# A change to a kernel

A Trainium2 kernel in raw Bass. Each change is traced through the code before it is run; then its result is given, and at the end why.

## The inputs

From the reference program:

~~~python
kernel_name = 'mk_macaron_d1_jaxref_r8_dc1da6'
~~~

The reference program's inputs, by name, type and shape:

~~~text
L0_attn_x: float32 [16, 256, 128]
L0_attn_Wq: float32 [128, 1024]
L0_attn_Wk: float32 [128, 1024]
L0_attn_Wv: float32 [128, 1024]
L0_attn_Wo: float32 [1024, 128]
L0_ffn_Wr: float32 [128, 8]
L0_ffn_br: float32 [8]
L0_ffn_W1: float32 [8, 128, 512]
L0_ffn_b1: float32 [8, 512]
L0_ffn_W2: float32 [8, 512, 128]
L0_ffn_b2: float32 [8, 128]
~~~

## The kernel

This version passes the check below. Parts that the changes do not touch are left out, as marked.

~~~python
from contextlib import ExitStack
import concourse.bass as bass
from concourse import mybir
F32 = mybir.dt.float32
F32R = mybir.dt.float32r
I32 = mybir.dt.int32
U32 = mybir.dt.uint32
ALU = mybir.AluOpType
ACT = mybir.ActivationFunctionType
AX = mybir.AxisListType
P = 128
BATCH, SEQ, D = 16, 256, 128
HEADS, HEAD = 16, 64
EXPERTS, DFF = 8, 512
TILES = BATCH * SEQ // P
QT = SEQ // P
PARTS = 2
PT = TILES // PARTS
NGP = PT + EXPERTS
NG = PARTS * NGP
# ... lines 21 to 24 left out
ROW = 4
RING = 4
C_ID, C_LOW, C_ONE = 0, P, 2 * P
C_ROPE = 3 * P
# ... lines 29 to 35 stand in the diff
    c = np.zeros((P, C_ALL), f)
    c[:, C_ID:C_ID + P] = np.eye(P, dtype=f)
    c[:, C_LOW:C_LOW + P] = np.triu(np.ones((P, P), f), 1)
    c[:, C_ONE:C_ONE + P] = 1
    pos = np.arange(SEQ, dtype=f)
    i = np.arange(HEAD // 2, dtype=f)
    cos, sin = [], []
    for s in (1.0, 4.0, 16.0):
        freq = f(1.0) / np.power(f(10000.0 * s), f(2.0) * i / f(HEAD), dtype=f)
        ang = pos[:, None] * freq[None, :]
        cos.append(np.cos(ang))
        sin.append(np.sin(ang))
    cos = np.mean(np.stack(cos), 0, dtype=f)
    sin = np.mean(np.stack(sin), 0, dtype=f)
    scale = f(HEAD) ** f(-0.5)
    for n, (a, b) in enumerate(((cos, cos), (sin, -sin))):
        t = np.concatenate([a, b], 1).reshape(QT, P, HEAD).transpose(1, 0, 2).reshape(P, QT * HEAD)
        at = C_ROPE + n * QT * HEAD
        c[:, at:at + QT * HEAD] = t * scale
        c[:, at + 2 * QT * HEAD:at + 3 * QT * HEAD] = t
# ... lines 56 to 66 stand in the diff
            return ctx.enter_context(nc.sbuf_tensor(name, shape, dt))
        def sem(name):
            return ctx.enter_context(nc.semaphore(name))
# ... lines 70 to 76 stand in the diff
        b1_col = sb("b1_col", [P, EXPERTS * FC])
# ... lines 78 to 84 stand in the diff
        w_lo = sb("w_lo", [P, 6, 512], F32R)
        Wo = sb("Wo", [P, HEADS // 2, D])
        stats = sb("stats", [P, TILES, 6])
        mv = sb("mv", [P, TILES, 2])
        ln = sb("ln", [P, 6, TILES])
        rstd = ln[:, 5, :]
# ... lines 91 to 114 stand in the diff
        V = sb("V", [P, 2, QT, 512])
        negmax = sb("negmax", [P, 2, QT])
        total = sb("total", [P, 2, QT])
        recip = sb("recip", [P, 2, QT])
        E = sb("E", [P, 4, QT, SEQ])
        W1_raw = (E[:, :, :, :].rearrange("p r t s -> p (r t s)"), V[:, :, :, :].rearrange("p h t s -> p (h t s)"))
        W1_HALF = EXPERTS * DFF // 2
        ET = sb("ET", [P, 2, QT * SEQ])
        OT = shared[:, :].rearrange("p (j s) -> p j s", j=HEADS // 2)
        ident = con[:, C_ID:C_ID + P]
        lower = con[:, C_LOW:C_LOW + P]
        ones_sq = con[:, C_ONE:C_ONE + P]
        def table(kind, which, tt):
            at = C_ROPE + ((2 * kind + which) * QT + tt) * HEAD
            return con[:, at:at + HEAD]
        x_in = [sem(f"x_in{n}") for n in range(4)]
        con_in = sem("con_in")
# ... lines 132 to 134 left out
        const_set = sem("const_set")
        zero_fill = sem("zero_fill")
# ... lines 137 to 140 left out
        w_lo_set = sem("w_lo_set")
# ... lines 142 to 152 left out
        def ffn_sems(n):
# ... lines 154 to 166 left out
            s.scattered = [sem(f"f{n}_scattered{k}") for k in range(PARTS)]
            s.xg_in = [sem(f"f{n}_xg_in{r}") for r in range(RING)]
            s.xt_mm = sem(f"f{n}_xt_mm")
# ... lines 170 to 173 left out
            s.ht_mm = sem(f"f{n}_ht_mm")
            s.ht_out = sem(f"f{n}_ht_out")
            s.y_mm = sem(f"f{n}_y_mm")
            s.y_out = sem(f"f{n}_y_out")
# ... lines 178 to 183 stand in the diff
        ln2_var = sem("ln2_var")
        ln2_sqrt = sem("ln2_sqrt")
        xn_set = sem("xn_set")
        xT_mm = sem("xT_mm")
# ... lines 188 to 193 left out
        turn_mm = sem("turn_mm")
# ... lines 195 to 204 left out
        pv_mm = sem("pv_mm")
        ot_set = sem("ot_set")
        wo_mm = sem("wo_mm")
        wo_added = sem("wo_added")
# ... lines 209 to 234 stand in the diff
                        store(part, q * RING + (r - behind), r)
            for j in range(NG - behind, NG):
                store(PARTS - 1, j, j % RING)
        def ffn_tensor(pe, s, n):
            for part in range(PARTS):
                if part == 0 and n == 1:
                    continue
                for g in range(part * PT // ROW, (part + 1) * PT // ROW):
                    turn_rows(pe, s, g)
                    if g == 0:
                        pe.wait_ge(small_in, 16 * 4)
                        pe.transpose(bank[5][:, 0:EXPERTS * FC], b1_rows[:, :],
                                     con[0:EXPERTS * FC, C_ID:C_ID + EXPERTS * FC]).then_inc(b1_turned, 1)
                    if g > part * PT // ROW:
                        logits(pe, s, g - 1)
                logits(pe, s, (part + 1) * PT // ROW - 1)
                rank(pe, s, part)
            def turn_x(j, r, q):
# ... lines 253 to 259 stand in the diff
            def expert(r):
                return pe.snap(experts[r % RING], min_val=0, max_val=EXPERTS - 1)
            def slot(q, r, w1=True, th=True, tx=True, w2=True, ahead=True):
                j, p = q * RING + r, r % 2
                if w1:
                    e = expert(r)
                    pe.wait_ge(s.xt_lo_out, j + 1)
                    if not (isinstance(j, int) and j < 2):
                        pe.wait_ge(s.h_out, j - 1)
                    for a, (xs, ws) in enumerate(((XT_hi, W1_hi), (XT_hi, W1_lo), (XT_lo, W1_hi))):
                        mm = pe.matmul(bank[1 + p][:, :], xs[:, p, :], ws[:, bass.ds(e * DFF, DFF)],
                                       start=(a == 0), stop=(a == 2))
                    mm.then_inc(s.h_mm, 1)
                    if ahead:
                        load_expert(q, r + 1)
                if th:
                    pe.wait_ge(s.h_out, j)
                    if not (isinstance(j, int) and j < 3):
                        pe.wait_ge(s.ht_out, j - 2)
                    for c in range(FC):
                        mm = pe.transpose(bank[3 + (1 - p)][:, c * P:(c + 1) * P],
                                          Hs[:, 1 - p, c * P:(c + 1) * P], ident)
                    mm.then_inc(s.ht_mm, 1)
                if tx:
                    turn_x(j + 2, (r + 2) % RING, q + (r + 2) // RING)
                if w2:
                    e2 = expert(r - 2)
                    pe.wait_ge(s.ht_out, j - 1)
                    if not (isinstance(j, int) and j < 4):
                        pe.wait_ge(s.y_out, j - 3)
                    for c in range(FC):
                        mm = pe.matmul(bank[5 + p][:, 0:D], HT[:, p, c, :],
                                       W2[:, bass.ds(e2 * (FC * D) + c * D, D)],
                                       start=(c == 0), stop=(c == FC - 1))
                    mm.then_inc(s.y_mm, 1)
            pe.wait_ge(s.routed, PARTS)
# ... lines 296 to 303 left out
            with pe.Fori(1, NG // RING - 1) as q:
                for r in range(RING):
                    slot(q, r)
            for r in range(RING):
                slot(NG // RING - 1, r, tx=r < 2, ahead=r < RING - 1)
            slot(NG // RING, 0, w1=False, tx=False)
            slot(NG // RING, 1, w1=False, th=False, tx=False)
        def turn_rows(pe, s, g):
            pe.wait_ge(s.normed, ROW * (g + 1))
# ... lines 313 to 319 stand in the diff
            cols = slice(part * PT * EXPERTS, (part + 1) * PT * EXPERTS)
            pe.matmul(bank[3][:, cols], lower, R[:, 3, cols], start=True, stop=True)
            pe.matmul(bank[4][:, cols], ones_sq, R[:, 3, cols], start=True, stop=True).then_inc(s.ranked, 1)
        def logits(pe, s, g):
            pe.wait_ge(s.turned_out, g + 1)
            for k in range(ROW):
                t = g * ROW + k
                mm = pe.matmul(bank[LOGIT_BANK][:, t * EXPERTS:(t + 1) * EXPERTS], XNT[:, g % 2, k * P:(k + 1) * P],
                               Wr[:, :], start=True, stop=True)
            mm.then_inc(s.logits, 1)
# ... lines 330 to 334 left out
        def turned_out(act, s, g):
# ... lines 336 to 338 left out
            act.activation(XNT[:, g % 2, :], bank[g % 2][:, :], ACT.Copy).then_inc(s.turned_out, 1)
        def ffn_scalar(act, s, n):
# ... lines 341 to 360 left out
            def copy_x(j, p):
                act.wait_ge(s.xt_mm, j + 1)
                if not (isinstance(j, int) and j < 2):
                    act.wait_ge(s.h_mm, j - 1)
                act.activation(XT_hi[:, p, :], bank[X_BANK[p]][:, 0:P], ACT.Copy).then_inc(s.xt_hi_out, 1)
            def slot(j, p, xt=True):
# ... lines 367 to 369 left out
                act.activation(Hs[:, p, :], bank[1 + p][:, :], ACT.Copy).then_inc(s.h_out, 1)
# ... lines 371 to 382 left out
            slot(NG - 3, 1)
            slot(NG - 2, 0, xt=False)
            slot(NG - 1, 1, xt=False)
        def norm_stats(dve, sl, s_var, s_sqrt, count):
            link(dve, dve.tensor_scalar(ln[:, 0, sl], mv[:, sl, 1], EPS, None, ALU.add))
# ... lines 388 to 393 left out
            link(dve, dve.reciprocal(rstd[:, sl], ln[:, 3, sl]))
        def row_stats(dve, part):
            for t in range(part * PT, (part + 1) * PT):
                if t % 8 == 0:
                    dve.wait_ge(x_in[t // 8], 16)
                ins = dve.bn_stats(stats[:, t, :], X[:, t, :])
            link(dve, ins)
        def aggregate(dve, tiles):
            for t in tiles:
                ins = dve.bn_aggr(mv[:, t, :], stats[:, t, :])
# ... lines 404 to 410 stand in the diff
            dve.wait_ge(w1_hi_set, 2)
            for k in range(2):
                cols = slice(k * W1_HALF, (k + 1) * W1_HALF)
                dve.tensor_tensor(W1_lo[:, cols], W1_raw[k], W1_hi[:, cols].bitcast(F32), ALU.subtract
                                  ).then_inc(w1_lo_set, 1)
        def ffn_vector(dve, s, n):
            if n == 0:
                for part in range(PARTS):
# ... lines 419 to 425 left out
            else:
                dve.wait_ge(wo_added, BATCH)
                for t in range(TILES - QT, TILES):
                    ins = dve.bn_stats(stats[:, t, :], X[:, t, :])
                link(dve, ins)
                aggregate(dve, range(TILES - QT, TILES))
# ... lines 432 to 436 left out
        def route(dve, s, n, part):
            if n == 0 and part == 0:
                dve.wait_ge(b1_turned, 1)
                dve.tensor_copy(b1_col[:, :], bank[5][:, 0:EXPERTS * FC]).then_inc(b1_set, 1)
                dve.wait_ge(b1_set, 1)
                dve.wait_ge(con_in, 16)
                dve.wait_ge(small_in, 16 * 4)
            def te(ap):
                return ap.rearrange("p (t e) -> p t e", e=EXPERTS)
            def et(ap):
                return ap.rearrange("p (e t) -> p e t", t=PT)
            def by_tile(v):
                return v.unsqueeze(2).to_broadcast([P, PT, EXPERTS])
            full = [P, PT, EXPERTS]
            desc = con[:, C_DESC:C_DESC + EXPERTS].unsqueeze(1).to_broadcast(full)
            sl = of_part(part)
            cols = slice(part * PT * EXPERTS, (part + 1) * PT * EXPERTS)
            lg, sh, cand, oh, ex, cnt, inc, exc = (R[:, k, cols] for k in range(8))
            mx, cm, se = (small[:, k, sl] for k in range(3))
            n_of, n_tiles, upto, before, adj = (small[:, k, part * PT:part * PT + EXPERTS] for k in range(3, 8))
            place_f, gate = small[:, 8, sl], small[:, 9, sl]
            dve.wait_ge(s.logits, (part + 1) * PT // ROW)
            link(dve, dve.tensor_tensor(te(lg), te(bank[LOGIT_BANK][:, cols]),
                                        br_all[:, :].unsqueeze(1).to_broadcast(full), ALU.add))
            link(dve, dve.tensor_reduce(mx, te(lg), AX.X, ALU.max))
            dve.tensor_tensor(te(sh), te(lg), by_tile(mx), ALU.subtract).then_inc(s.shifted, 1)
            link(dve, dve.tensor_tensor(te(cand), te(lg), by_tile(mx), ALU.is_equal))
            link(dve, dve.tensor_tensor(te(cand), te(cand), desc, ALU.mult))
            link(dve, dve.tensor_reduce(cm, te(cand), AX.X, ALU.max))
# ... lines 466 to 472 stand in the diff
            thr = con[:, C_THR:C_THR + PT].unsqueeze(1).to_broadcast([P, EXPERTS, PT])
            link(dve, dve.tensor_tensor(et(cand), n_of.unsqueeze(2).to_broadcast([P, EXPERTS, PT]), thr, ALU.is_gt))
            link(dve, dve.tensor_reduce(n_tiles, et(cand), AX.X, ALU.add))
            link(dve, dve.tensor_tensor_scan(upto, ones[:, 0:EXPERTS], n_tiles, 0.0, ALU.mult, ALU.add))
# ... lines 477 to 479 left out
            link(dve, dve.tensor_tensor(et(inc), et(exc), adj.unsqueeze(2).to_broadcast([P, EXPERTS, PT]), ALU.add))
            link(dve, dve.tensor_tensor(te(cand), te(bank[3][:, cols]),
                                        et(inc).rearrange("p e t -> p t e"), ALU.add))
            link(dve, dve.tensor_tensor(cand, cand, oh, ALU.mult))
            link(dve, dve.tensor_reduce(place_f, te(cand), AX.X, ALU.add))
            dve.tensor_copy(place[:, sl], place_f).then_inc(s.placed, 1)
            tiles = slice(part * NGP, (part + 1) * NGP)
            le = [P, NGP, EXPERTS - 1]
            link(dve, dve.tensor_tensor(first_le[:, part, :, :], upto[:, 0:EXPERTS - 1].unsqueeze(1).to_broadcast(le),
                                        con[:, C_TIX:C_TIX + NGP].unsqueeze(2).to_broadcast(le), ALU.is_le))
            link(dve, dve.tensor_reduce(expert_f[:, tiles], first_le[:, part, :, :], AX.X, ALU.add))
            dve.tensor_copy(expert_of[:, tiles], expert_f[:, tiles]).then_inc(s.routed, 1)
            dve.wait_ge(s.exped, part + 1)
            link(dve, dve.tensor_reduce(se, te(ex), AX.X, ALU.add))
            link(dve, dve.reciprocal(gate, se))
# ... lines 495 to 501 stand in the diff
            dve.wait_ge(s.routed, PARTS)
            experts = [dve.alloc_register(f"dve_f{n}_expert{r}") for r in range(RING)]
            def load_expert(q, r):
                dve.reg_load(experts[r % RING], expert_of[0:1, bass.ds(q * RING + r, 1)])
            def expert(r):
                return dve.snap(experts[r % RING], min_val=0, max_val=EXPERTS - 1)
            def relu(q, r, ahead=True):
# ... lines 509 to 511 left out
                if not (isinstance(j, int) and j < 2):
                    dve.wait_ge(s.y_mm, j - 1)
                for c in range(FC):
                    ins = dve.tensor_scalar(HT[:, p, c, :], bank[3 + p][:, c * P:(c + 1) * P],
                                            b1_col[:, bass.ds(e * FC + c, 1)], 0.0, ALU.add, ALU.max)
# ... lines 517 to 532 stand in the diff
            load_expert(0, 0)
            for j in range(3):
                x_lo(j, j)
            for j in range(RING):
                relu(0, j)
                x_lo(j + 3, j + 3)
                if j >= 1:
# ... lines 540 to 579 stand in the diff
                pool.wait_ge(w_hi_set, 1)
# ... lines 581 to 598 stand in the diff
        FIRST_QK_BANK = (4, 5, 6)
        ACT_PROBS = (0, 8, 10)
        REST_AT = 1 + PT // 4
        V_AT = ((4, 5), (6, 7))
        PROB_LAG, TURN_LAG, PV_LAG = 2, 3, 4
        def behind(b, h, lag):
            return (b - 1, h - lag + HEADS) if h < lag else (b, h - lag)
        def pe_turn_x(pe, b, first=False):
# ... lines 607 to 609 left out
            for t in range(QT):
                mm = pe.transpose(bank[TX_BANK][:, t * P:(t + 1) * P], xn[:, t, :], ident)
            mm.then_inc(xT_mm, 1)
        def pe_project(pe, tau, half, m):
            kind, t = m // QT, m % QT
            bk = m % 2
            n = tau if isinstance(tau, int) else tau[0]
            if m == 0:
                pe.wait_ge(xT_lo_set, (tau - half) // 2 + 1 if isinstance(tau, int) else tau[1] + 1)
# ... lines 619 to 625 left out
            for a, (xs, ws) in enumerate(((xT_hi, w_hi), (xT_hi, w_lo), (xT_lo, w_hi))):
                mm = pe.matmul(bank[bk][:, :], xs[:, t * P:(t + 1) * P], ws[:, 2 * kind + half, :],
                               start=(a == 0), stop=(a == 2))
            mm.then_inc(proj_mm, 1)
        def pe_turn_qk(pe, n, half, j, wo_before=None, at=QK_BANK):
# ... lines 631 to 636 left out
            for kind in range(2):
                for t in range(QT):
                    mm = pe.transpose(bank[at][:, (kind * QT + t) * P:(kind * QT + t + 1) * P],
                                      rot[:, kind, t, j * P:(j + 1) * P], ident)
            mm.then_inc(turn_mm, 1)
        def pe_scores(pe, b, h, first=False):
# ... lines 643 to 650 left out
            for t in range(QT):
                for a, (x1, x2) in enumerate(((0, 0), (0, 1), (1, 0))):
                    mm = pe.matmul(bank[2 + h % 2][:, t * SEQ:(t + 1) * SEQ], q[x1][:, t * P:(t + 1) * P], k[x2],
                                   start=(a == 0), stop=(a == 2))
            mm.then_inc(score_mm, 1)
        def pe_turn_e(pe, b, h, first=False):
# ... lines 657 to 663 left out
            for kt in range(QT):
                for t in range(QT):
                    mm = pe.transpose(bank[4 + h % 2][:, kt * SEQ + t * P:kt * SEQ + (t + 1) * P],
                                      E[:, h % 4, t, kt * P:(kt + 1) * P], ident)
            mm.then_inc(et_mm, 1)
        def pe_pv(pe, b, h, first=False):
# ... lines 670 to 676 left out
            for kt in range(QT):
                mm = pe.matmul(bank[7][at:at + HEAD, 0:SEQ], V[:, half, kt, i * HEAD:(i + 1) * HEAD],
                               ET[:, h % 2, kt * SEQ:(kt + 1) * SEQ], start=(kt == 0), stop=(kt == QT - 1))
            mm.then_inc(pv_mm, 1)
        def pe_wo(pe, b, b_prev, last=False):
# ... lines 682 to 684 left out
            for t in range(QT):
                for j in range(HEADS // 2):
                    mm = pe.matmul(bank[LAST_WO_BANK if last else WO_BANK][:, t * D:(t + 1) * D], OT[:, j, t * P:(t + 1) * P], Wo[:, j, :],
                                   start=(j == 0), stop=(j == HEADS // 2 - 1))
            mm.then_inc(wo_mm, 1)
        def pe_batch(pe, b, first=False, last=False):
            for half in range(2):
# ... lines 692 to 695 left out
                for i in range(HALF):
# ... lines 697 to 710 left out
                    if last and half == 1 and i >= HALF - PT // ROW:
                        g = i - (HALF - PT // ROW)
                        if g == 0:
                            pe.wait_ge(v_set, 2 * 2 * BATCH)
                            pe.wait_ge(qk_lo_set, 4 * 2 * BATCH)
# ... lines 716 to 720 left out
        def attention_tensor(pe):
            pe.wait_ge(w_lo_set, 1)
# ... lines 723 to 739 left out
        def act_hi(act, n, half, j, at=QK_BANK):
            act.wait_ge(turn_mm, 4 * n + j + 1)
            act.activation(qk_hi[:, half, j, :, :], bank[at][:, :].rearrange("p (k s) -> p k s", k=2),
                           ACT.Copy).then_inc(qk_hi_set, 1)
        def act_v(act, n, half, t):
            act.wait_ge(proj_mm, 6 * n + 5 + t)
            act.activation(V[:, half, t, :], bank[t % 2][:, :], ACT.Copy).then_inc(v_set, 1)
        def act_x_hi(act, b):
            act.wait_ge(xT_mm, b + 1)
            act.activation(xT_hi[:, :], bank[TX_BANK][:, 0:SEQ], ACT.Copy).then_inc(xT_hi_set, 1)
        def act_ot(act, b, j, first=False):
# ... lines 751 to 753 left out
            act.activation(OT[:, j, :], bank[7][:, 0:SEQ], ACT.Copy).then_inc(ot_set, 1)
        def act_et(act, b, h, first=False):
# ... lines 756 to 758 left out
            act.activation(ET[:, h % 2, :], bank[4 + h % 2][:, :], ACT.Copy).then_inc(et_set, 1)
        def act_exp(act, b, h, first=False):
# ... lines 761 to 772 left out
        def act_batch(act, b, first=False, last=False):
# ... lines 774 to 822 left out
        def dve_xn(dve, b, first=False):
# ... lines 824 to 835 left out
        def dve_rope(dve, n, half, m, first=False):
# ... lines 837 to 845 left out
            dve.tensor_tensor(rot_w[:, pb, :].rearrange("p (h j d) -> p h j d", j=2, h=HALF)[:, :, ::-1, :],
                              src.rearrange("p (h j d) -> p h j d", j=2, h=HALF),
                              table(kind, 1, t).rearrange("p (j d) -> p j d", j=2).unsqueeze(1)
                              .to_broadcast([P, HALF, 2, HEAD // 2]), ALU.mult).then_inc(rope_w, 1)
        def dve_lo(dve, n, half, j, at=QK_BANK):
# ... lines 851 to 853 left out
        def dve_max(dve, b, h):
            dve.wait_ge(score_mm, HEADS * b + h + 1)
            dve.tensor_reduce(negmax[:, h % 2, :], bank[2 + h % 2][:, :].rearrange("p (t s) -> p t s", t=QT),
                              AX.X, ALU.max, negate=True).then_inc(max_set, 1)
# ... lines 858 to 866 left out
        def dve_wo(dve, b, last=False):
# ... lines 868 to 871 left out
        def dve_measure(dve, b):
            dve.wait_ge(wo_added, b + 1)
            for t in range(QT):
                row = bass.ds(b * QT + t, 1)
                dve.bn_stats(stats[:, row, :].squeeze(1), X[:, row, :].squeeze(1)).then_inc(ffn[1].measured, 1)
        def dve_batch(dve, b, first=False, last=False, rest=False):
            for half in range(2):
# ... lines 879 to 881 left out
                for i in range(HALF):
# ... lines 883 to 887 left out
                    if not (first and h < PROB_LAG):
                        dve_prob(dve, *behind(b, h, PROB_LAG))
# ... lines 890 to 894 left out
                    if half == 0 and i == 4 and not last:
# ... lines 896 to 898 left out
                    if half == 0 and i == 6 and not last:
                        dve_x_lo(dve, b + 1)
                    if half == 0 and i == 7 and not first:
                        dve_measure(dve, b - 1)
                    if last and half == 1 and i == 1:
# ... lines 904 to 911 stand in the diff
                        t = PT + (b - 1) * 4 + (i - 4)
                        add_back(dve, ffn[0], t)
                        dve.wait_ge(ffn[0].added, t + 1)
                        dve.bn_stats(stats[:, bass.ds(t, 1), :].squeeze(1),
                                     X[:, bass.ds(t, 1), :].squeeze(1)).then_inc(ffn[0].measured, 1)
        def attention_vector(dve):
# ... lines 918 to 924 left out
            for g in range(PT // ROW, TILES // ROW):
                dve.wait_ge(ffn[0].gathered[g], 16 * ROW)
            with dve.Fori(1, REST_AT) as b:
                dve_batch(dve, b, rest=True)
            dve.wait_ge(ffn[0].measured, TILES)
            aggregate(dve, range(PT - RING, TILES))
            norm_stats(dve, slice(PT - RING, TILES), ln2_var, ln2_sqrt, 2)
            with dve.Fori(REST_AT, BATCH - 1) as b:
                dve_batch(dve, b)
            dve_batch(dve, BATCH - 1, last=True)
            for h in range(HEADS - PROB_LAG, HEADS):
                dve_prob(dve, BATCH - 1, h)
            dve.wait_ge(ffn[1].measured, TILES - QT)
            route(dve, ffn[1], 1, 0)
            aggregate(dve, range(PT, TILES - QT))
            dve_wo(dve, BATCH - 1, last=True)
            dve.wait_ge(wo_added, BATCH)
        def pool_rot(pool, n, m):
            pool.wait_ge(rope_w, 4 * n + m + 1)
            if m == 0 and not (isinstance(n, int) and n == 0):
                pool.wait_ge(turn_mm, 4 * n)
# ... lines 946 to 952 stand in the diff
            for n in range(1, 3):
                for m in range(4):
                    pool_rot(pool, n, m)
                for t in range(PT + (n - 1) * PT // 2, PT + n * PT // 2):
                    gather(pool, ffn[0], t)
# ... lines 958 to 963 stand in the diff
                             w1[k * EXPERTS // 2:(k + 1) * EXPERTS // 2].rearrange("e p f -> p e f")).then_inc(w1_in, 16)
        @block.sync
        def _(sp):
            sp.dma_start(con[:, :], consts).then_inc(con_in, 16)
            for g in range(4):
                sp.dma_start(X[:, 8 * g:8 * g + 8, :], x_t[:, 8 * g:8 * g + 8, :]).then_inc(x_in[g], 16)
            sp.dma_start(Wr[:, :], wr).then_inc(small_in, 16)
            sp.dma_start(br_all[:, :], br.rearrange("(a e) -> a e", a=1).to_broadcast([P, EXPERTS])).then_inc(small_in, 16)
# ... lines 972 to 981 stand in the diff
            for k, w in enumerate((wq, wk, wv)):
# ... lines 983 to 992 stand in the diff
            sp.wait_ge(out_done, 16 * (TILES // ROW))
        @block.tensor
        def _(pe):
            pe.wait_ge(con_in, 16)
            ffn_tensor(pe, ffn[0], 0)
            attention_tensor(pe)
            ffn_tensor(pe, ffn[1], 1)
        @block.scalar
        def _(act):
            ffn_scalar(act, ffn[0], 0)
            attention_scalar(act)
# ... lines 1004 to 1017 stand in the diff
            ffn_gpsimd(pool, ffn[0], 0)
            attention_gpsimd(pool)
            ffn_gpsimd(pool, ffn[1], 1)
def even_odd(w):
    return w.reshape(D, HEADS, HEAD // 2, 2).transpose(0, 1, 3, 2).reshape(D, HEADS * HEAD)
def kernel(L0_attn_x, L0_attn_Wq, L0_attn_Wk, L0_attn_Wv, L0_attn_Wo, L0_ffn_Wr, L0_ffn_br, L0_ffn_W1, L0_ffn_b1,
           L0_ffn_W2, L0_ffn_b2):
    import numpy as np
    import concourse.bacc as bacc
    from concourse.bass_utils import run_bass_kernel_spmd
    arrays = {
        "x": np.asarray(L0_attn_x), "wq": even_odd(np.asarray(L0_attn_Wq)), "wk": even_odd(np.asarray(L0_attn_Wk)),
        "wv": np.asarray(L0_attn_Wv), "wo": np.asarray(L0_attn_Wo), "wr": np.asarray(L0_ffn_Wr),
        "br": np.asarray(L0_ffn_br), "w1": np.asarray(L0_ffn_W1), "b1": np.asarray(L0_ffn_b1),
        "w2": np.asarray(L0_ffn_W2), "b2": np.asarray(L0_ffn_b2), "consts": constants(),
    }
    arrays = {f"in_{name}": np.ascontiguousarray(a) for name, a in arrays.items()}
    nc = bacc.Bacc("TRN2", target_bir_lowering=False, num_devices=1)
    args = [nc.dram_tensor(name, a.shape, mybir.dt.from_np(a.dtype), kind="ExternalInput").ap()
            for name, a in arrays.items()]
    out = nc.dram_tensor("out_0", (BATCH, SEQ, D), F32, kind="ExternalOutput").ap()
# ... lines 1039 to 1041 left out
~~~

## The check

Each version is built for the chip and then run in the instruction-level simulator with its race detector on. The run must end, and the outputs must be finite and agree with the reference within bounds. A version can fail by a data race, a semaphore race, a deadlock, NaN or inf, wrong values, a read of memory that it has not written, or a refusal by the build. The simulator fills memory that was never written with NaN and refuses most reads of bytes that still belong to an earlier tile. The race detector takes semaphore waits and drains, with what follows from them, as order. Queue order serves between TensorE's matmuls and transposes, except in the row-tile case below; on another engine it does not order a compute instruction's write after an earlier compute instruction's read, whatever the distance. It also counts as data races, when nothing orders them, two engines on one PSUM bank and 32-partition quadrant, reads included; two matmuls from different row tiles of one tiling mode into one bank and quadrant; and two Pool instructions in which different Q7 cores both read or both write the same 16 partitions, the cores being counted from each operand's start partition. A wait on an engine's compute instruction covers its earlier compute instructions. Most reads of SBUF or PSUM bytes last written under another tensor's name are refused, padding included.

## Change 1, to the kernel above

~~~diff
--- before.py
+++ after.py
@@ -29,7 +29,8 @@
 C_DESC = C_ROPE + 4 * QT * HEAD
 C_THR = C_DESC + EXPERTS
 C_TIX = C_THR + PT
-C_ALL = C_TIX + NGP
+C_TOKEN = C_TIX + NGP
+C_ALL = C_TOKEN + PT + 1
 def constants():
     import numpy as np
     f = np.float32
@@ -56,11 +57,14 @@
     c[:, C_DESC:C_DESC + EXPERTS] = np.arange(EXPERTS, 0, -1)
     c[:, C_THR:C_THR + PT] = P * np.arange(PT)
     c[:, C_TIX:C_TIX + NGP] = np.arange(NGP)
+    c[:, C_TOKEN:C_TOKEN + PT + 1] = P * np.arange(PT + 1)[None, :] + np.arange(P)[:, None]
     return c
 def macaron_kernel(nc, x, wq, wk, wv, wo, wr, br, w1, b1, w2, b2, consts, out):
     x_t = x.rearrange("b (n p) d -> p (b n) d", p=P)
     out_t = out.rearrange("b (n p) d -> p (b n) d", p=P)
-    grouped_x = [nc.dram_tensor(f"grouped_x{k}", [NGP * P, D], F32).ap() for k in range(PARTS)]
+    WIDTH = (D, D + 1)
+    grouped_x = [nc.dram_tensor(f"grouped_x{k}", [NGP * P, WIDTH[k]], F32).ap() for k in range(PARTS)]
+    results = nc.dram_tensor("results", [(PT + 1) * P, D], F32).ap()
     grouped_y = [nc.dram_tensor(f"grouped_y{k}", [NGP * P, D], F32).ap() for k in range(PARTS)]
     with ExitStack() as ctx:
         def sb(name, shape, dt=F32):
@@ -70,7 +74,7 @@
         bank = [ctx.enter_context(nc.psum_tensor(f"bank{n}", [P, 512], F32)) for n in range(8)]
         con = sb("con", [P, C_ALL])
         X = sb("X", [P, TILES, D])
-        XN = sb("XN", [P, TILES, D])
+        XN = sb("XN", [P, TILES, D + 1])
         W1_hi = sb("W1_hi", [P, EXPERTS * DFF], F32R)
         W2 = sb("W2", [P, EXPERTS * FC * D])
         b1_rows = sb("b1_rows", [EXPERTS * FC, P])
@@ -78,7 +82,7 @@
         b2_all = sb("b2_all", [P, EXPERTS * D])
         Wr = sb("Wr", [P, EXPERTS])
         br_all = sb("br_all", [P, EXPERTS])
-        zero = sb("zero", [P, D])
+        blank = sb("blank", [P, D + 1])
         ones = sb("ones", [P, PT * EXPERTS])
         w_raw = sb("w_raw", [P, 6, 512])
         w_hi = sb("w_hi", [P, 6, 512], F32R)
@@ -91,24 +95,26 @@
         XNT = sb("XNT", [P, 2, ROW * P])
         R = sb("R", [P, 8, TILES * EXPERTS])
         small = sb("small", [P, 12, TILES])
-        first_le = sb("first_le", [P, PARTS, NGP, EXPERTS - 1])
         expert_f = sb("expert_f", [P, NG])
         expert_of = sb("expert_of", [P, NG], I32)
         place = sb("place", [P, TILES], U32)
         half_gate = sb("half_gate", [P, TILES])
-        XG = sb("XG", [P, RING, D])
+        XG = sb("XG", [P, RING, D + 1])
+        token = sb("token", [P, NGP + 1], U32)
         XT_hi = sb("XT_hi", [P, 2, P], F32R)
         XT_lo = sb("XT_lo", [P, 2, P], F32R)
         shared = sb("shared", [P, 4 * DFF])
         Hs = shared[:, 0:2 * DFF].rearrange("p (r f) -> p r f", r=2)
         HT = shared[:, 2 * DFF:4 * DFF].rearrange("p (r c t) -> p r c t", r=2, c=FC)
         Y = sb("Y", [P, RING, D])
+        first_le = Y[:, :, :].rearrange("p r d -> p (r d)")[:, 0:PARTS * NGP * (EXPERTS - 1)].rearrange(
+            "p (k n e) -> p k n e", k=PARTS, e=EXPERTS - 1)
         xn = sb("xn", [P, QT, D])
         xT_hi = sb("xT_hi", [P, SEQ], F32R)
         xT_lo = sb("xT_lo", [P, SEQ], F32R)
         rot_u = sb("rot_u", [P, 2, 512])
         rot_w = sb("rot_w", [P, 2, 512])
-        rot = XN[:, 0:2 * QT * 4, :].rearrange("p (k t c) d -> p k t (c d)", k=2, t=QT)
+        rot = w_raw[:, 0:2 * QT, :].rearrange("p (k t) c -> p k t c", k=2)
         qk_hi = sb("qk_hi", [P, 2, PAIRS, 2, SEQ], F32R)
         qk_lo = sb("qk_lo", [P, 2, PAIRS, 2, SEQ], F32R)
         W1_lo = qk_hi[:, :, :, :, :].rearrange("p h j k s -> p (h j k s)")
@@ -178,6 +184,8 @@
             s.y_stored = [sem(f"f{n}_y_stored{r}") for r in range(RING)]
             s.gathered = [sem(f"f{n}_gathered{r}") for r in range(TILES // ROW)]
             s.added = sem(f"f{n}_added")
+            s.token_set = sem(f"f{n}_token_set")
+            s.y_sent = [sem(f"f{n}_y_sent{r}") for r in range(RING)]
             s.measured = sem(f"f{n}_measured")
             return s
         ffn = [ffn_sems(0), ffn_sems(1)]
@@ -209,26 +217,27 @@
         attn_done = wo_added
         block = ctx.enter_context(nc.Block())
         LOGIT_BANK, X_BANK = 6, (0, 7)
-        def ffn_load_store(sp, s):
+        def ffn_load_store(sp, s, n):
             def load(part, j, r, free):
-                if free is not None:
+                if n == 1 and part == 1 and not (isinstance(j, int) and j < NGP + RING - 1):
+                    sp.wait_ge(s.token_set, free - (NGP - 1))
+                elif free is not None:
                     sp.wait_ge(s.xt_mm, free)
-                sp.dma_start(XG[:, r, :], grouped_x[part][bass.ds((j - part * NGP) * P, P), :]).then_inc(s.xg_in[r], 16)
+                sp.dma_start(XG[:, r, 0:WIDTH[part]], grouped_x[part][bass.ds((j - part * NGP) * P, P), :]
+                             ).then_inc(s.xg_in[r], 16)
             def store(part, j, r):
+                if n == 1 and part == 1:
+                    return
                 sp.wait_ge(s.y_out, j + 1)
                 sp.dma_start(grouped_y[part][bass.ds((j - part * NGP) * P, P), :], Y[:, r, :]).then_inc(s.y_stored[r], 16)
             behind = 2 * RING
             for part in range(PARTS):
                 sp.wait_ge(s.scattered[part], 16 * PT)
+                for j in range(part * NGP, part * NGP + behind):
+                    load(part, j, j % RING, j - RING + 1 if j >= RING else None)
+                    if part == 1:
+                        store(0, j - behind, j % RING)
                 first = part * NGP // RING
-                if part == 0:
-                    for j in range(behind):
-                        load(0, j, j % RING, j - RING + 1 if j >= RING else None)
-                else:
-                    with sp.Fori(first, first + behind // RING) as q:
-                        for r in range(RING):
-                            load(part, q * RING + r, r, q * RING + (r - RING + 1))
-                            store(part - 1, q * RING + (r - behind), r)
                 with sp.Fori(first + behind // RING, first + NGP // RING) as q:
                     for r in range(RING):
                         load(part, q * RING + r, r, q * RING + (r - RING + 1))
@@ -253,7 +262,7 @@
                 pe.wait_ge(s.xg_in[r], (q + 1) * 16)
                 if not (isinstance(j, int) and j < 2):
                     pe.wait_ge(s.xt_lo_out, j - 1)
-                pe.transpose(bank[X_BANK[r % 2]][:, 0:P], XG[:, r, :], ident).then_inc(s.xt_mm, 1)
+                pe.transpose(bank[X_BANK[r % 2]][:, 0:P], XG[:, r, 0:D], ident).then_inc(s.xt_mm, 1)
             experts = [pe.alloc_register(f"f{n}_expert{r}") for r in range(RING)]
             def load_expert(q, r):
                 pe.reg_load(experts[r % RING], expert_of[0:1, bass.ds(q * RING + r, 1)])
@@ -313,7 +322,7 @@
             if g >= 2:
                 pe.wait_ge(s.turned_out, g - 1)
             for k in range(ROW):
-                mm = pe.transpose(bank[g % 2][:, k * P:(k + 1) * P], XN[:, g * ROW + k, :], ident)
+                mm = pe.transpose(bank[g % 2][:, k * P:(k + 1) * P], XN[:, g * ROW + k, 0:D], ident)
             mm.then_inc(s.turned, 1)
         def rank(pe, s, part):
             pe.wait_ge(s.onehot, part + 1)
@@ -404,7 +413,7 @@
             link(dve, ins)
         def normalise(dve, s, tiles):
             for t in tiles:
-                dve.tensor_scalar(XN[:, t, :], X[:, t, :], mv[:, t, 0:1], rstd[:, t:t + 1],
+                dve.tensor_scalar(XN[:, t, 0:D], X[:, t, :], mv[:, t, 0:1], rstd[:, t:t + 1],
                                   ALU.subtract, ALU.mult).then_inc(s.normed, 1)
         def split_w1(dve, n):
             dve.wait_ge(w1_in, 16 * 2 * (n + 1))
@@ -466,7 +475,7 @@
             dve.tensor_tensor(te(oh), te(cand), by_tile(cm), ALU.is_equal).then_inc(s.onehot, 1)
             dve.wait_ge(s.ranked, part + 1)
             link(dve, dve.tensor_copy(et(cnt), te(bank[4][:, cols]).rearrange("p t e -> p e t")))
-            dve.wait_ge(const_set, 2)
+            dve.wait_ge(const_set, 4)
             link(dve, dve.tensor_tensor_scan(inc, ones[:, :], cnt, 0.0, ALU.mult, ALU.add))
             link(dve, dve.tensor_tensor(exc, inc, cnt, ALU.subtract))
             link(dve, dve.tensor_reduce(n_of, et(cnt), AX.X, ALU.add))
@@ -495,7 +504,7 @@
             link(dve, dve.tensor_scalar(half_gate[:, sl], gate, 0.5, None, ALU.mult))
         def add_back(dve, s, t):
             row = slice(t, t + 1) if isinstance(t, int) else bass.ds(t, 1)
-            dve.scalar_tensor_tensor(out=X[:, row, :].squeeze(1), in0=XN[:, row, :].squeeze(1),
+            dve.scalar_tensor_tensor(out=X[:, row, :].squeeze(1), in0=XN[:, row, 0:D].squeeze(1),
                                      scalar=half_gate[:, row], in1=X[:, row, :].squeeze(1),
                                      op0=ALU.mult, op1=ALU.add).then_inc(s.added, 1)
         def multiply(dve, s, n):
@@ -517,16 +526,21 @@
                 ins.then_inc(s.ht_out, 1)
                 if ahead:
                     load_expert(q, r + 1)
-            def x_lo(j, r):
+            def x_lo(j, r, tokens=False):
                 dve.wait_ge(s.xt_hi_out, j + 1)
+                if tokens:
+                    dve.tensor_copy(token[:, bass.ds(j - (NGP - 1), 1)], XG[:, r % RING, D:D + 1]
+                                    ).then_inc(s.token_set, 1)
                 if not (isinstance(j, int) and j < 2):
                     dve.wait_ge(s.h_mm, j - 1)
                 dve.tensor_tensor(XT_lo[:, r % 2, :], bank[X_BANK[r % 2]][:, 0:P], XT_hi[:, r % 2, :].bitcast(F32),
                                   ALU.subtract).then_inc(s.xt_lo_out, 1)
-            def add_b2(j, r, stores):
+            def add_b2(j, r, stores, sent=False):
                 e = expert(r)
                 dve.wait_ge(s.y_mm, j + 1)
-                if stores is not None:
+                if sent:
+                    dve.wait_ge(s.y_sent[r], (stores - NGP // RING) * 16)
+                elif stores is not None:
                     dve.wait_ge(s.y_stored[r], stores * 16)
                 dve.tensor_tensor(Y[:, r, :], bank[5 + r % 2][:, 0:D], b2_all[:, bass.ds(e * D, D)],
                                   ALU.add).then_inc(s.y_out, 1)
@@ -540,40 +554,49 @@
                     add_b2(j - 1, j - 1, None)
             last = NG // RING - 1
             back = NG // RING - PT // RING
-            def turn(q, groups, end=False):
+            def turn(q, groups, end=False, tokens=False, sent=False):
                 for r in range(RING):
                     relu(q, r, ahead=not (end and r == RING - 1))
                     if not end or r + 3 < RING:
-                        x_lo(q * RING + (r + 3), r + 3)
+                        x_lo(q * RING + (r + 3), r + 3, tokens)
                     t = (q - back) * RING + r
                     if groups:
                         add_back(dve, s, t)
-                    add_b2(q * RING + (r - 1), (r - 1) % RING, q if r else q - 1)
+                    add_b2(q * RING + (r - 1), (r - 1) % RING, q if r else q - 1,
+                           sent=sent or (n == 1 and isinstance(q, int) and q == NGP // RING + 1 and r >= 1))
                     if groups:
                         if n == 0:
                             dve.wait_ge(s.added, t + 1)
                             dve.bn_stats(stats[:, bass.ds(t, 1), :].squeeze(1),
                                          X[:, bass.ds(t, 1), :].squeeze(1)).then_inc(s.measured, 1)
-            for first, end, groups in ((1, back, ()), (back, back + PT // RING // 2, (0, 1)),
-                                       (back + PT // RING // 2, last, (2, 3))):
+            half_back = back + PT // RING // 2
+            ranges = ((back, half_back, (0, 1)), (half_back, last, (2, 3)))
+            part_1 = NGP // RING
+            if n == 0:
+                ranges = ((1, back, ()),) + ranges
+            else:
+                ranges = ((1, part_1 - 1, ()), (part_1 - 1, part_1 + 1, ())) + ranges
+            for first, end, groups in ranges:
+                if n == 1 and first == back:
+                    for q in range(part_1 + 1, back):
+                        turn(q, (), tokens=True)
                 for g in groups:
                     dve.wait_ge(s.gathered[g], 16 * ROW)
                 with dve.Fori(first, end) as q:
-                    turn(q, groups)
+                    turn(q, groups, tokens=n == 1 and first >= part_1 - 1, sent=n == 1 and first >= back)
             if n == 0:
                 dve.wait_ge(s.measured, PT - RING)
                 aggregate(dve, range(PT - RING))
                 norm_stats(dve, slice(0, PT - RING), ln2_var, ln2_sqrt, 1)
-            turn(last, True, end=True)
-            add_b2(NG - 1, RING - 1, NG // RING - 1)
+            turn(last, True, end=True, tokens=n == 1, sent=n == 1)
+            add_b2(NG - 1, RING - 1, NG // RING - 1, sent=n == 1)
         def ffn_gpsimd(pool, s, n):
             for part in range(PARTS):
                 pool.wait_ge(s.placed, part + 1)
-                if n == 0 and part == 0:
-                    pool.wait_ge(zero_fill, 16 * PARTS)
+                pool.wait_ge(zero_fill, 16 * (PARTS if n == 0 else PARTS + 1))
                 for t in range(part * PT, (part + 1) * PT):
                     pool.indirect_dma_start(out=grouped_x[part], out_offset=bass.IndirectOffsetOnAxis(ap=place[:, t:t + 1], axis=0),
-                                            in_=XN[:, t, :], in_offset=None).then_inc(s.scattered[part], 16)
+                                            in_=XN[:, t, 0:WIDTH[part]], in_offset=None).then_inc(s.scattered[part], 16)
             if n == 0:
                 pool.wait_ge(attn_w_in, 16 * 7)
                 pool.tensor_copy(w_hi[:, :, :], w_raw[:, :, :]).then_inc(w_hi_set, 1)
@@ -581,18 +604,22 @@
                 pool.tensor_tensor(w_lo[:, :, :], w_raw[:, :, :], w_hi[:, :, :].bitcast(F32),
                                    ALU.subtract).then_inc(w_lo_set, 1)
             results_stored(pool, s, 0)
-            for t in range(PT):
+            for t in range(PT if n == 0 else ROW):
                 gather(pool, s, t)
             if n == 1:
-                results_stored(pool, s, 1)
-                for t in range(PT, TILES):
-                    gather(pool, s, t)
+                for k in range(NGP):
+                    pool.wait_ge(s.y_out, NGP + k + 1)
+                    pool.wait_ge(s.token_set, k + 2)
+                    pool.indirect_dma_start(out=results, out_offset=bass.IndirectOffsetOnAxis(ap=token[:, k + 1:k + 2], axis=0),
+                                            in_=Y[:, k % RING, :], in_offset=None).then_inc(s.y_sent[k % RING], 16)
+                    if ROW + k < PT:
+                        gather(pool, s, ROW + k)
         def results_stored(pool, s, part):
             for r in range(RING):
                 pool.wait_ge(s.y_stored[r], 16 * (part + 1) * (NGP // RING))
             pool.wait_ge(s.scattered[part], 16 * PT)
         def gather(pool, s, t):
-            pool.indirect_dma_start(out=XN[:, t, :], out_offset=None, in_=grouped_y[t // PT],
+            pool.indirect_dma_start(out=XN[:, t, 0:D], out_offset=None, in_=grouped_y[t // PT],
                                     in_offset=bass.IndirectOffsetOnAxis(ap=place[:, t:t + 1], axis=0)
                                     ).then_inc(s.gathered[t // ROW], 16)
         WO_BANK, LAST_WO_BANK, TX_BANK, QK_BANK = 6, 7, 0, 6
@@ -904,8 +931,6 @@
                         dve.wait_ge(ffn[1].measured, PT)
                         aggregate(dve, range(PT))
                         norm_stats(dve, of_part(0), ffn[1].var_ready, ffn[1].sqrt_ready, 1)
-                    if last and half == 1 and i == 2:
-                        dve.wait_ge(turn_mm, 4 * 2 * BATCH)
                     if last and half == 1 and 2 <= i < 2 + PT // ROW:
                         normalise(dve, ffn[1], range((i - 2) * ROW, (i - 1) * ROW))
                     if half == 1 and i >= 4 and rest:
@@ -946,7 +971,7 @@
             pool.tensor_tensor(rot[:, m // QT, m % QT, :], rot_u[:, m % 2, :], rot_w[:, m % 2, :],
                                ALU.add).then_inc(rot_set, 1)
         def attention_gpsimd(pool):
-            pool.wait_ge(ffn[0].added, PT)
+            pool.wait_ge(w_lo_set, 1)
             for m in range(4):
                 pool_rot(pool, 0, m)
             results_stored(pool, ffn[0], 1)
@@ -958,6 +983,9 @@
             with pool.Fori(3, 2 * BATCH) as n:
                 for m in range(4):
                     pool_rot(pool, n, m)
+        def blank_rows(sp, k):
+            sp.dma_start(grouped_x[k].rearrange("(n p) d -> p n d", p=P),
+                         blank[:, 0:WIDTH[k]].unsqueeze(1).to_broadcast([P, NGP, WIDTH[k]])).then_inc(zero_fill, 16)
         def load_w1(sp):
             for k in range(2):
                 sp.dma_start(W1_raw[k].rearrange("p (e f) -> p e f", e=EXPERTS // 2),
@@ -972,10 +1000,9 @@
             sp.dma_start(b1_rows[:, :], b1.rearrange("e (c p) -> (e c) p", p=P)).then_inc(small_in, 16)
             sp.dma_start(b2_all[:, :], b2.rearrange("(a e) d -> a (e d)", a=1).to_broadcast([P, EXPERTS * D])
                          ).then_inc(small_in, 16)
-            sp.wait_ge(const_set, 1)
+            sp.wait_ge(const_set, 2)
             for k in range(PARTS):
-                sp.dma_start(grouped_x[k].rearrange("(n p) d -> p n d", p=P),
-                             zero[:, :].unsqueeze(1).to_broadcast([P, NGP, D])).then_inc(zero_fill, 16)
+                blank_rows(sp, k)
             load_w1(sp)
             sp.dma_start(W2[:, :].rearrange("p (e c d) -> p e c d", e=EXPERTS, c=FC),
                          w2.rearrange("e (c p) d -> p e c d", p=P)).then_inc(ffn_w_in, 16)
@@ -983,10 +1010,17 @@
                 for half in range(2):
                     sp.dma_start(w_raw[:, 2 * k + half, :], w[:, 512 * half:512 * half + 512]).then_inc(attn_w_in, 16)
             sp.dma_start(Wo[:, :, :], wo.rearrange("(j p) d -> p j d", p=P)).then_inc(attn_w_in, 16)
-            ffn_load_store(sp, ffn[0])
+            ffn_load_store(sp, ffn[0], 0)
+            blank_rows(sp, 1)
             sp.wait_ge(pv_mm, HEADS * BATCH)
             load_w1(sp)
-            ffn_load_store(sp, ffn[1])
+            ffn_load_store(sp, ffn[1], 1)
+            for r in range(RING):
+                sp.wait_ge(ffn[1].y_sent[r], 16 * (NGP // RING))
+            for g in range(PT // ROW, TILES // ROW):
+                sp.dma_start(XN[:, ROW * g:ROW * g + ROW, 0:D],
+                             results[P * (ROW * g - PT):P * (ROW * g - PT + ROW), :].rearrange("(n p) d -> p n d", p=P)
+                             ).then_inc(ffn[1].gathered[g], 16)
             for g in range(TILES // ROW):
                 sp.wait_ge(ffn[1].added, ROW * (g + 1))
                 sp.dma_start(out_t[:, ROW * g:ROW * g + ROW, :], X[:, ROW * g:ROW * g + ROW, :]).then_inc(out_done, 16)
@@ -1004,14 +1038,17 @@
             ffn_scalar(act, ffn[1], 1)
         @block.vector
         def _(dve):
-            dve.memset(zero[:, :], 0.0).then_inc(const_set, 1)
+            dve.memset(blank[:, 0:D], 0.0).then_inc(const_set, 1)
+            dve.wait_ge(con_in, 16)
+            dve.tensor_copy(blank[:, D:D + 1], con[:, C_TOKEN + PT:C_TOKEN + PT + 1]).then_inc(const_set, 1)
+            dve.tensor_copy(XN[:, PT:TILES, D], con[:, C_TOKEN:C_TOKEN + PT]).then_inc(const_set, 1)
             dve.memset(ones[:, :], 1.0).then_inc(const_set, 1)
             ffn_vector(dve, ffn[0], 0)
             attention_vector(dve)
             ffn_vector(dve, ffn[1], 1)
             for t in range(PT, TILES):
                 if t % ROW == 0:
-                    dve.wait_ge(ffn[1].gathered[t // ROW], 16 * ROW)
+                    dve.wait_ge(ffn[1].gathered[t // ROW], 16)
                 add_back(dve, ffn[1], t)
         @block.gpsimd
         def _(pool):
~~~

### Trace

1. Hunks, with PT=16, NGP=24, NG=48, TILES=32, RING=ROW=4.
- `con` gains C_TOKEN, 17 columns, value 128·column+partition.
- `grouped_x[1]` is 129 wide; new DRAM `results`, 17·128 rows.
- `XN`, `XG` become 129 wide; `zero` becomes `blank`; new `token` [P,25]; `first_le` becomes a view of `Y`; `rot` moves from `XN` to `w_raw[:, 0:4]`.
- New semaphores `token_set`, `y_sent[r]`.
- `load` waits on `token_set` for n=1, part 1; `store` is dropped there; the prologue is unrolled.
- `0:D` slices in the transposes, `normalise`, `add_back`, `gather`.
- `const_set` waits become 4 (DVE) and 2 (SP).
- `x_lo` copies tokens; `add_b2` waits on `y_sent`; DVE loops are re-cut.
- Pool scatters `Y` to `results`; `zero_fill` wait 32/48.
- DVE's `turn_mm` wait is removed; `attention_gpsimd` waits on `w_lo_set`.
- `blank_rows(sp, 1)` after FFN 0; SP reads `results` into `XN`; new DVE preamble; final `gathered` wait is 16.

2. `const_set`: DVE increments in the order blank zeros (1), blank token (2), XN tokens (3), `ones` (4). SP waits 2 before reading `blank`; `route` waits 4 before `ones`. Pool's part-1 scatter of `XN[:, t, 0:129]` waits on `placed`, a later DVE instruction, which covers the token write. Part 0 moves only `0:128`, so the unwritten column 128 of tiles 0–15 is never scattered. Closed.

3. `first_le` in `Y`: 2·24·7=336 of 512 floats, same tensor name. Is the FFN-1 write ordered after FFN 0's stores read `Y`? Pool waits `results_stored(pool, ffn[0], 1)` (192 per ring, all 12 stores) before gathers that DVE waits on with `gathered[4..7]` in `attention_vector`, ahead of `route(dve, ffn[1], 1, 0)`. The first `add_b2` write follows `dve.wait_ge(s.routed, PARTS)`, covering the reduce that reads `first_le`. Both directions are ordered.

4. `rot` in `w_raw`: the last reader is Pool's `w_lo` subtraction, and `pool.wait_ge(w_lo_set, 1)` precedes `pool_rot`. The removed `turn_mm` wait protected `XN` while `rot` lived there; `normalise` of FFN 1 no longer overlaps `rot`. The dropped `ffn[0].added` wait had the same purpose.

5. Token indices. `x_lo(j)` runs with j=4q+r+3. Tokens start at q=5, giving j=23 and column 0; the increment for j brings `token_set` to j−22. The last turn (q=11, r=0) gives j=47, column 24, count 25. Pool's trip k waits k+2, tile j=24+k, and uses column k+1=j−23. Match. For j=23 `XG[:, 3, 128]` was last loaded in FFN 0 part 1 (width 129), so it is written. The copy follows `xt_hi_out` ← `xt_mm` ← `xg_in`, so the load has landed.

6. `load` for n=1, part 1: j≥27 waits `token_set` ≥ (j−3)−23=j−26, the copy of tile j−4, in the same slot. j=27 waits 1 (tile 23); j=47 waits 21 (tile 43). That copy follows the transpose of j−4, so PE's read is covered too. j=24..26 keep `xt_mm`, and tiles 20–22 have no copy. In the `Fori`, j is symbolic and ≥32. Correct throughout.

7. `add_b2` slot reuse, n=1. Ranges: q 1–4, q 5–6, static q=7 (back=8), q 8–9, q=10, last 11. q=6,r=1: j=24 waits `y_stored[0]`≥96, the store of tile 20. q=7,r=0: j=27 waits `y_stored[3]`≥96, tile 23. q=7,r=1: j=28 waits `y_sent[0]`≥16, tile 24. q=8,r=0: j=31, `y_sent[3]`≥16. j=47: (11−6)·16=80, tile 43. Each ring has one DMA in flight, since the next send needs `y_out` from the guarded write.

8. Deadlock? SP's prologue: load 28 waits the token of tile 24 (q=5), store(0,23) waits `y_out` 24 (q=6,r=0). DVE at j=24 needs store 20, issued after load 28, whose wait is met earlier. `gathered[0,1]` (tiles 0–7) are needed at q=8; Pool issues tile 7 at k=3, needing `y_out` 28 (q=7,r=0). `gathered[2,3]` at q=10; tile 15 at k=11 needs `y_out` 36 (q=9,r=0). No cycle.

9. Second `blank_rows(sp, 1)`: it rewrites `grouped_x[1]`. FFN 0's scatters were waited on by SP (`scattered[1]`). Are the loads complete? `ffn_load_store` ends with store 47 waiting `y_out` 48, which follows PE's waits on `xg_in` for every tile. Ordered.

10. `zero_fill` now has three DMAs. Pool waits 32 in FFN 0 and 48 in FFN 1. Could the third increment help meet 32? The third DMA is issued after SP waits `scattered`, which follows Pool's wait. The Trainium skill, "DMA: Bandwidth & Descriptors", warns that DMAs in flight on one semaphore can fill each other's count; here only full totals are waited on.

11. `gathered[4..7]` of FFN 1 each get one SP DMA, waited at 16. SP first waits `y_sent[r]`≥96, all 24 sends, which follow the scatters that read `XN[16:32]`. `results` rows 0–2047 are each written once, since every token of part 1 has a place. `add_back` then adds half_gate·result for token 128·(t−16)+p, the same pairing as before.

12. Padding rows. A row of `grouped_x[1]` that no token fills keeps the blank token 2048+p. Within one send, partition p targets 2048+p, so indices are unique, as the same skill page requires of one indirect scatter. Across sends, do two DMAs write the same `results` row? 2048 tokens fill 24·128=3072 rows, so 1024 rows are padding. The tiles used number at most 16+7=23, so tile 23 is wholly padding; at least 896 more padding rows lie in tiles 0–22. If tile 22 or 21 or 20 has any padding row, it shares a dump row with tile 23. Tile 22 is either unused (all padding) or the last tile of an expert; 23 used tiles need nearly every expert to end in a tile almost empty, so it is padded. Sends k=22 and k=23 therefore both write rows 2048+p.

13. Is send 23 ordered after send 22? Pool waits only `y_out` ≥ 48 and `token_set` ≥ 25. `y_out` for tile j carries DVE's wait on `y_sent` for tile j−4 alone, so send k is ordered after k−4 and earlier, never k−1..k−3. Pool has no `y_sent` wait between sends. The same skill page states that DMAs on one queue are not ordered and that only the completion semaphore orders them. The writes to the dump rows are an unordered write-after-write in DRAM.

14. Space: `XN` +128 B, `token` 100 B, `con` +68 B, against 1344 B freed by `first_le`; no growth. The fp32→U32 copy repeats the form of `place`.

15. Weighing: counts, slots and values close, and the dump rows are never read, so values would be right. The open fault is step 13: neighbouring indirect scatters write `results[2048+p]` with nothing ordering them, which happens for any routing. The uncertainty is how the detector tracks indirect destinations: scatters into `grouped_x` are concurrent but hit distinct rows, which suggests tracking by actual row. The forecast is a data race in DRAM, met in FFN 1 part 1.

Verdict before the run: it fails with a data race (chance of passing: 30 in 100).

### Result

The version failed with a data race.

~~~text
RaceCondition: Single-core race (core 0)
WRITE(results) without proper synchronization with prior op WRITE(results) that updates f1_y_sent2 to 16, but this WRITE only waited on f1_y_sent2 >= 0. Both are SDMA packets (numbered per (queue, engine) ring, over the whole run, in the order their producers registered them): prior is packet #104 on SWDGE queue 0 (qPoolDynamic) engine 15; current is packet #108 on SWDGE queue 0 (qPoolDynamic) engine 15: same ring (engine 15), but no packet from #104 up to (not including) #108 carries DMB or WB, and a bit on the later packet itself orders nothing before it. Remedy: DMB or WB on the earlier pac [cut]
Prior Instruction I-9434 :  PL DMACopy out=[dt.float32@results_set:[[128, 2176], [1, 128]]] in=[dt.float32@Y_set+256:[[512, 128], [1, 128]], dt.uint32@token_set+3:[[25, 128], [1, 1]], R[Pool_last_index_9432]] queue=qPoolDynamic mode=Copy oob_is_err=True cce_op=AluOpType.bypass single_packet=False ant_dge_precooked=False  update:S[f1_y_sent2]+=16
Current Instruction I-9450 :  PL DMACopy out=[dt.float32@results_set:[[128, 2176], [1, 128]]] in=[dt.float32@Y_set:[[512, 128], [1, 128]], dt.uint32@token_set+5:[[25, 128], [1, 1]], R[Pool_last_index_9448]] queue=qPoolDynamic mode=Copy oob_is_err=True cce_op=AluOpType.bypass single_packet=False ant_dge_precooked=False  update:S[f1_y_sent0]+=16
~~~

## Trying a fix

Steps 12 and 13 found it. The message, cut at its remedy, pairs send 2 (`f1_y_sent2`, `token_set+3`, packet #104) with send 4 (`token_set+5`, packet #108), both into `results`. Each send must wait for its predecessor's full count; Pool is the one issuer.

~~~diff
--- before.py
+++ after.py
@@ -611,4 +611,6 @@
                     pool.wait_ge(s.y_out, NGP + k + 1)
                     pool.wait_ge(s.token_set, k + 2)
+                    if k > 0:
+                        pool.wait_ge(s.y_sent[(k - 1) % RING], 16 * ((k - 1) // RING + 1))
                     pool.indirect_dma_start(out=results, out_offset=bass.IndirectOffsetOnAxis(ap=token[:, k + 1:k + 2], axis=0),
                                             in_=Y[:, k % RING, :], in_offset=None).then_inc(s.y_sent[k % RING], 16)
~~~

Send k now follows the completion of send k-1, so all writes to the rows from 2048 on form one chain. The count for k=23 is 16*6=96 on ring 2, its sixth send. The next increment of that ring is issued after the wait, and Pool waits only for a send already issued, so no cycle arises. What remains is a fault hidden behind the first, in the final reads of `results` or the second `blank_rows`. Chance of passing: 86 in 100.

The patched version passed the check.

The run confirms that the unordered sends were the fault and that none stood behind it in the check (the patched version was not run on a chip). The patch cures it and gives up the overlap between sends; later gathers queue behind the added waits.

"Each send must wait" is too strong: distinct dump rows would also do. After k=23's wait, `y_sent[2]` has no "next increment".

## Why change 1 failed

The rule is the message's: sharing a ring does not order two writes. The Trainium skill, "DMA: Bandwidth & Descriptors", agrees and offers the completion semaphore as the ordering, not the barrier bits that the message suggests.

Before the change nothing was scattered by token here: `store` wrote each tile to its own 128 rows of `grouped_y[1]`, padding included, so two stores never met.

By the code only the checker objects: SP reads back rows 0–2047 of `results` alone, so either writer of a dump row may win (not run on a chip).

The trace in hindsight. Steps 12 and 13 decided it, and both hold. The trace argued the overlap on sends 22 and 23; the run met it earlier, inside the window that step 13 named. Step 15 guessed that the detector tracks indirect destinations by row. The patched version supports that: its scatters into `grouped_x` are still unordered among themselves and pass. Step 3 rested partly on left-out lines of `ffn_vector`, and step 14 took the fp32→U32 copy by likeness to `place`; the patched version keeps both and passes. Step 14 left out the growth of `XG` (16 B) and of `blank` (4 B); with both counted its conclusion still holds. The trace named no second fault, and none showed.

To carry over. When padding rows of an indirect scatter are sent to a dump area, check that the indices differ across all scatters that can be in flight together, not only within one DMA. A wait that guards reuse of the source slot orders send k only after send k−RING and earlier.
